# Reordering the per-slot Q pipeline: feature, broadcast and reciprocal placement, and new PSUM areas for the fold, second-norm transposes and next-pair front

A Trainium2 kernel in raw Bass, reviewed for correctness before it was run.

## The reference

~~~python
import numpy as np
import jax
import jax.numpy as jnp
def _softmax(x, axis=-1):
    return jax.nn.softmax(x, axis=axis)
def _gelu(x):
    return jax.nn.gelu(x, approximate=True)
def _silu(x):
    return jax.nn.silu(x)
def _sigmoid(x):
    return jax.nn.sigmoid(x)
def _layernorm(x, axis=-1, eps=1e-05):
    m = jnp.mean(x, axis=axis, keepdims=True)
    v = jnp.var(x, axis=axis, keepdims=True)
    return (x - m) / jnp.sqrt(v + eps)
def _scatter_add(tgt, idx, src, axis=0):
    return tgt.at[idx].add(src)
def _segment_sum(src, seg, n):
    return jax.ops.segment_sum(src, seg, n)
kernel_name = 'mk_conv_attn_hybrid_d2_conv_nchw128_r2_bd0cf8'
def setup_inputs(seed: int=0):
    np.random.seed(seed)
    _w = jnp.asarray
    def _rec_inputs():
        import jax
        import jax.numpy as jnp
        _gk = jax.random.key(seed)
        x = -0.0002023 + 1 * jax.random.normal(jax.random.fold_in(_gk, 1), (16, 64, 56, 56), jnp.float32)
        return x
    x = _rec_inputs()
    def _L0_conv_setup():
        import math
        import jax, jax.numpy as jnp
        import numpy as np
        from jax import lax
        N, C, H, W = (16, 64, 56, 56)
        def _conv(x, w, padding, dilation=(1, 1), groups=1):
            return lax.conv_general_dilated(x, w, window_strides=(1, 1), padding=[(padding[0], padding[0]), (padding[1], padding[1])], rhs_dilation=dilation, dimension_numbers=('NCHW', 'OIHW', 'NCHW'), feature_group_count=groups)
        key = jax.random.key(seed)
        ks = jax.random.split(key, 6)
        x = jax.random.normal(ks[0], (N, C, H, W), jnp.float32)
        w2 = jax.random.normal(ks[1], (C, C, 1, 3), jnp.float32) * 0.05
        p6w = jax.random.normal(ks[2], (1, C, 7, 1), jnp.float32) * 0.02
        w7 = jax.random.normal(ks[3], (C, 1, 1, 5), jnp.float32) * 0.05
        w8 = jax.random.normal(ks[4], (C, 1, 5, 5), jnp.float32) * 0.05
        p9w = jax.random.normal(ks[5], (1, 1, 7, C), jnp.float32) * 0.02
        return {'x': x, 'w2': w2, 'p6w': p6w, 'w7': w7, 'w8': w8, 'p9w': p9w}
    _L0_conv_all = _L0_conv_setup()
    _L0_conv_in = {k: v for k, v in _L0_conv_all.items() if k in ('w2', 'p6w', 'w7', 'w8', 'p9w')}
    del _L0_conv_all
    def _L1_attn_setup():
        import jax, jax.numpy as jnp
        import numpy as np
        B, S, D, H = (4, 2048, 64, 16)
        DH = D * H
        key = jax.random.key(seed)
        ks = jax.random.split(key, 10)
        sc = lambda fan: 1.0 / np.sqrt(fan)
        return {'x': jax.random.normal(ks[0], (B, S, D), jnp.float32), 'mask': jnp.ones((B, S), jnp.bool_), 'wq_w': jax.random.normal(ks[1], (DH, D), jnp.float32) * sc(D), 'wq_b': jax.random.normal(ks[2], (DH,), jnp.float32) * 0.01, 'wk_w': jax.random.normal(ks[3], (DH, D), jnp.float32) * sc(D), 'wk_b': jax.random.normal(ks[4], (DH,), jnp.float32) * 0.01, 'wv_w': jax.random.normal(ks[5], (DH, D), jnp.float32) * sc(D), 'wv_b': jax.random.normal(ks[6], (DH,), jnp.float32) * 0.01, 'dense_w': jax.random.normal(ks[7], (D, DH), jnp.float32) * sc(DH), 'dense_b': jax.random.normal(ks[8], (D,), jnp.float32) * 0.01}
    _L1_attn_all = _L1_attn_setup()
    _L1_attn_in = {k: v for k, v in _L1_attn_all.items() if k in ('mask', 'wq_w', 'wq_b', 'wk_w', 'wk_b', 'wv_w', 'wv_b', 'dense_w', 'dense_b')}
    del _L1_attn_all
    def _L1_ffn_setup():
        import jax, jax.numpy as jnp
        import numpy as np
        B, S, D, E, H, O, K = (256, 1024, 64, 32, 256, 64, 8)
        key = jax.random.key(seed)
        k0, k1, k2, k3 = jax.random.split(key, 4)
        x = jax.random.normal(k0, (B, S, D), dtype=jnp.float32)
        gate_w = jax.random.normal(k1, (E, D), dtype=jnp.float32) * (1.0 / np.sqrt(D))
        gate_b = jnp.zeros((E,), dtype=jnp.float32)
        weight1 = jax.random.uniform(k2, (E, D + 1, H), dtype=jnp.float32, minval=-1.0, maxval=1.0) * (1.0 / np.sqrt(D + 1))
        weight2 = jax.random.uniform(k3, (E, H + 1, O), dtype=jnp.float32, minval=-1.0, maxval=1.0) * (1.0 / np.sqrt(H + 1))
        return {'x': x, 'gate_w': gate_w, 'gate_b': gate_b, 'weight1': weight1, 'weight2': weight2}
    _L1_ffn_all = _L1_ffn_setup()
    _L1_ffn_in = {k: v for k, v in _L1_ffn_all.items() if k in ('gate_w', 'gate_b', 'weight1', 'weight2')}
    del _L1_ffn_all
    return {'x': x, 'L0_conv_w2': _L0_conv_in['w2'], 'L0_conv_p6w': _L0_conv_in['p6w'], 'L0_conv_w7': _L0_conv_in['w7'], 'L0_conv_w8': _L0_conv_in['w8'], 'L0_conv_p9w': _L0_conv_in['p9w'], 'L1_attn_mask': _L1_attn_in['mask'], 'L1_attn_wq_w': _L1_attn_in['wq_w'], 'L1_attn_wq_b': _L1_attn_in['wq_b'], 'L1_attn_wk_w': _L1_attn_in['wk_w'], 'L1_attn_wk_b': _L1_attn_in['wk_b'], 'L1_attn_wv_w': _L1_attn_in['wv_w'], 'L1_attn_wv_b': _L1_attn_in['wv_b'], 'L1_attn_dense_w': _L1_attn_in['dense_w'], 'L1_attn_dense_b': _L1_attn_in['dense_b'], 'L1_ffn_gate_w': _L1_ffn_in['gate_w'], 'L1_ffn_gate_b': _L1_ffn_in['gate_b'], 'L1_ffn_weight1': _L1_ffn_in['weight1'], 'L1_ffn_weight2': _L1_ffn_in['weight2']}
def reference(x, L0_conv_w2, L0_conv_p6w, L0_conv_w7, L0_conv_w8, L0_conv_p9w, L1_attn_mask, L1_attn_wq_w, L1_attn_wq_b, L1_attn_wk_w, L1_attn_wk_b, L1_attn_wv_w, L1_attn_wv_b, L1_attn_dense_w, L1_attn_dense_b, L1_ffn_gate_w, L1_ffn_gate_b, L1_ffn_weight1, L1_ffn_weight2):
    import jax
    import jax.numpy as jnp
    def _L0_conv_ref(x, w2, p6w, w7, w8, p9w):
        import math
        import jax, jax.numpy as jnp
        import numpy as np
        from jax import lax
        N, C, H, W = (16, 64, 56, 56)
        def _conv(x, w, padding, dilation=(1, 1), groups=1):
            return lax.conv_general_dilated(x, w, window_strides=(1, 1), padding=[(padding[0], padding[0]), (padding[1], padding[1])], rhs_dilation=dilation, dimension_numbers=('NCHW', 'OIHW', 'NCHW'), feature_group_count=groups)
        n, c, h, w = x.shape
        xp = jnp.pad(x, ((0, 0), (0, 0), (0, 0), (6, 6)))
        t1 = jnp.stack([xp[..., 2 * k:2 * k + w] for k in range(7)], axis=2)
        t2 = _conv(x, w2, (0, 1))
        t3 = jnp.einsum('nakhw,nbhw->nakb', t1, x) / math.sqrt(h * w)
        t2p = jnp.pad(t2, ((0, 0), (0, 0), (3, 3), (0, 0)))
        t4 = jnp.stack([t2p[:, :, k:k + h, :] for k in range(7)], axis=2)
        t6 = p6w * t3
        t7 = _conv(t2, w7, (0, 2), groups=c)
        t8 = _conv(x, w8, (4, 4), dilation=(2, 2), groups=c)
        t9 = p9w * t6
        t10 = jnp.einsum('nakb,nakhw->nbhw', t9, t4) / math.sqrt(c * 7)
        t11 = t10 - t7
        t12 = t8 - t11
        return t12
    def _L1_attn_ref(x, mask, wq_w, wq_b, wk_w, wk_b, wv_w, wv_b, dense_w, dense_b):
        import jax, jax.numpy as jnp
        import numpy as np
        B, S, D, H = (4, 2048, 64, 16)
        DH = D * H
        b, s, d = x.shape
        h = wq_w.shape[0] // d
        q = (x @ wq_w.T + wq_b).reshape(b, s, h, d)
        k = (x @ wk_w.T + wk_b).reshape(b, s, h, d)
        v = (x @ wv_w.T + wv_b).reshape(b, s, h, d)
        q = jax.nn.elu(q) + 1.0
        k = jax.nn.elu(k) + 1.0
        pos = 1.57 * jnp.arange(s, dtype=x.dtype) / s
        cos = jnp.cos(pos)[None, :, None, None]
        sin = jnp.sin(pos)[None, :, None, None]
        q_cos, q_sin = (q * cos, q * sin)
        k_cos, k_sin = (k * cos, k * sin)
        kv_cos = jnp.einsum('bshx,bshz->bhxz', k_cos, v)
        kv_sin = jnp.einsum('bshx,bshz->bhxz', k_sin, v)
        qkv = jnp.einsum('bshx,bhxz->bshz', q_cos, kv_cos) + jnp.einsum('bshx,bhxz->bshz', q_sin, kv_sin)
        denom = 1.0 / (jnp.einsum('bshd,bhd->bsh', q_cos, k_cos.sum(axis=1)) + jnp.einsum('bshd,bhd->bsh', q_sin, k_sin.sum(axis=1)) + 1e-05)
        o = qkv * denom[..., None]
        concat = o.reshape(b, s, h * d)
        return concat @ dense_w.T + dense_b
    def _L1_ffn_ref(x, gate_w, gate_b, weight1, weight2):
        import jax, jax.numpy as jnp
        import numpy as np
        B, S, D, E, H, O, K = (256, 1024, 64, 32, 256, 64, 8)
        Bn, Sn, Dn = x.shape
        logits = jnp.einsum('bsd,ed->bse', x, gate_w) + gate_b
        probs = jax.nn.softmax(logits, axis=1)
        vals, idx = jax.lax.top_k(probs.transpose(0, 2, 1), K)
        topv = vals.transpose(0, 2, 1)
        topi = idx.transpose(0, 2, 1)
        flat_idx = topi.reshape(Bn, K * E)
        gathered = jnp.take_along_axis(x, flat_idx[:, :, None], axis=1)
        gathered = gathered.reshape(Bn, K, E, Dn)
        pooled = jnp.einsum('bked,bke->bed', gathered, topv)
        ones = jnp.ones((E, Bn, 1), dtype=x.dtype)
        h = jnp.concatenate([pooled.transpose(1, 0, 2), ones], axis=-1)
        h = jax.nn.gelu(jnp.einsum('ebd,edh->ebh', h, weight1), approximate=False)
        h = jnp.concatenate([h, ones], axis=-1)
        out = jnp.einsum('ebh,eho->ebo', h, weight2)
        out = out.transpose(1, 0, 2)
        weighted = jnp.einsum('beo,bke->bkeo', out, topv).reshape(Bn, K * E, O)
        outputs = jnp.zeros((Bn, Sn, O), dtype=x.dtype)
        outputs = outputs.at[jnp.arange(Bn)[:, None], flat_idx].add(weighted)
        return outputs
    def _gn(v, G=32, eps=1e-05):
        B_, C_, H_, W_ = v.shape
        g = v.reshape(B_, G, C_ // G, H_, W_)
        m = jnp.mean(g, axis=(2, 3, 4), keepdims=True)
        s = jnp.var(g, axis=(2, 3, 4), keepdims=True)
        return ((g - m) / jnp.sqrt(s + eps)).reshape(v.shape)
    def _ln_c(v, eps=1e-06):
        m = jnp.mean(v, axis=1, keepdims=True)
        s = jnp.var(v, axis=1, keepdims=True)
        return (v - m) / jnp.sqrt(s + eps)
    def _ln_t(v, eps=1e-05):
        m = jnp.mean(v, axis=-1, keepdims=True)
        s = jnp.var(v, axis=-1, keepdims=True)
        return (v - m) / jnp.sqrt(s + eps)
    def _to_tokens(v):
        B_, C_, H_, W_ = v.shape
        return v.reshape(B_, C_, H_ * W_).transpose(0, 2, 1)
    def _from_tokens(t, like):
        B_, C_, H_, W_ = like.shape
        return t.transpose(0, 2, 1).reshape(B_, C_, H_, W_)
    x = x + _L0_conv_ref(_gn(x), L0_conv_w2, L0_conv_p6w, L0_conv_w7, L0_conv_w8, L0_conv_p9w)
    t = _to_tokens(x)
    t = t + _L1_attn_ref(_ln_t(t), L1_attn_mask, L1_attn_wq_w, L1_attn_wq_b, L1_attn_wk_w, L1_attn_wk_b, L1_attn_wv_w, L1_attn_wv_b, L1_attn_dense_w, L1_attn_dense_b)
    t = t + _L1_ffn_ref(_ln_t(t), L1_ffn_gate_w, L1_ffn_gate_b, L1_ffn_weight1, L1_ffn_weight2)
    x = _from_tokens(t, x)
    return x
_drawn_inputs = setup_inputs
def setup_inputs(seed=0):
    import zlib
    import numpy as np
    out = dict(_drawn_inputs(seed))
    spreads = {'L1_ffn_gate_b': (0.0, 2.0)}
    factors = {'L0_conv_p6w': 8.0,
     'L0_conv_p9w': 8.0,
     'L1_attn_wq_w': 8.0,
     'L1_attn_wq_b': 200.0,
     'L1_attn_wk_w': 4.785,
     'L1_attn_wk_b': 200.0,
     'L1_attn_wv_w': 2.706,
     'L1_attn_wv_b': 5.893,
     'L1_attn_dense_b': 6.16,
     'L1_ffn_gate_w': 8.0,
     'L1_ffn_weight1': 8.0,
     'L1_ffn_weight2': 8.0}
    for name, (base, spread) in spreads.items():
        noise = np.random.default_rng([zlib.crc32(name.encode()), seed]).standard_normal(out[name].shape)
        drawn = base * np.exp(spread * noise) if base else spread * noise
        out[name] = jnp.asarray(drawn.astype(out[name].dtype))
    for name, factor in factors.items():
        out[name] = (out[name] * factor).astype(out[name].dtype)
    return out
~~~

## The kernel before

This version passed the check below.

Parts that the change does not touch are left out, as marked.

~~~python
import math
import concourse.bass as bass
from concourse import mybir
from contextlib import ExitStack
F32, F16, BF16 = mybir.dt.float32, mybir.dt.float16, mybir.dt.bfloat16
ALU = mybir.AluOpType
ACT = mybir.ActivationFunctionType
AX = mybir.AxisListType
P = 128
IMAGES, C, H, W = 16, 64, 56, 56
S = H * W
PAIRS = IMAGES // 2
HEADS = 16
FEAT = HEADS * C
NCHUNK = FEAT // P
ROWS = 8
PIX = ROWS * W
NPIX = S // PIX
TILES = (S + P - 1) // P
LAST = S - (TILES - 1) * P
GROUP = 2 * PIX // P
GROUPS = [(g, min(GROUP, TILES - g)) for g in range(0, TILES, GROUP)]
NG = len(GROUPS)
SUB = PIX // 2
COLGROUP = 8
STEPS = 2 * NPIX
EXPERTS, HIDDEN = 32, 256
PADH, PITCH = H + 8, W + 6
GSIZE = 4 + PADH * PITCH + 8
PADH2, PADW2 = H + 6, W + 4
SPLIT = PITCH // 2
COLS = SPLIT + 6
HALFP = 2 * H
COLGROUPS = [(g, min(COLGROUP, COLS - g)) for g in range(0, COLS, COLGROUP)]
STRIP = 32
TURN = STRIP // 2
STRIPS = P // STRIP
KTILES = 2 * TILES
TAPS = [(8, k) for k in range(25)] + [(7, k) for k in (0, 1, 3, 4)]
PIECES = len(TAPS) * NG
YT_TILES = [None, None, 0, 1]
SUM_TILES = [None, None, 0, 4]
STD_TILE = 8
SCALE_TILES = [None, None, 9, 10]
SPLIT_TILES = [None, None, 11, 12]
UTS_TILES = [None, 2, 13, 15]
DIAGONALS = 8
HALVES = (slice(0, C), slice(C, P))
CORR_SCALE = -1.0 / math.sqrt(S * 7 * C)
FIRST_TAPS = TAPS[:25 - DIAGONALS] + TAPS[25:]
FIRST_PIECES = len(FIRST_TAPS) * NG
STATS_TILE, MEAN_TILE, CENTRE_TILE, VAR_TILE, NORM_TILE = 3, 12, 13, 15, 16
K_PIECES, FRONT_PIECES, Q_PIECES, DRAIN_PIECES = 1, 8, (1, 0, 1, 1), 2
SLOTS = 4 * STEPS
DEN_LAG, SUM_LAG, RB_LAG, OUT_LAG, PARTS_LAG, FOLD_LAG = 4, 5, 8, 9, 13, 18
FOLD_SLOTS = {8 * n + FOLD_LAG: n for n in range(NPIX)}
FRONT_SLOTS = {SLOTS + n: n for n in range(NPIX)}
LN2_SLOTS = {28: 0, 44: 1, 60: 2, 68: 3}
ALL_SLOTS = 69
BACK = 4
LN_EPS, GN_EPS, DEN_EPS = 1e-5, 1e-5, 1e-5
CONV_PARTS = [((2 * g * ROWS, (2 * g + 1) * ROWS), ROWS) for g in range(NG - 1)]
CONV_PARTS += [((H - ROWS, H - ROWS // 2), ROWS // 2)]
def slot_of_step(j, lag):
    return j >= lag and (j - lag) % 4 == 0 and (j - lag) // 4 < STEPS
def tile_rows(t):
    return LAST if t == TILES - 1 else P
class Signal:
    def __init__(self, sem, per_pair, setup=0, unit=1):
        self.sem, self.per, self.setup, self.unit = sem, per_pair, setup, unit
    def first(self, n):
        return self.sem, n * self.unit
    def at(self, pair, n):
        return self.sem, pair * (self.per * self.unit) + (self.setup + n) * self.unit
    def after(self, n):
        return self.sem, (self.setup + PAIRS * self.per + n) * self.unit
def program(nc, x, w2, p6w, w7, w8, p9w, wq_w, wq_b, wk_w, wk_b, wv_w, wv_b, dense_w, dense_b,
            gate_w, gate_b, weight1, weight2, ident_c, avg_c, cst_c, cs_c,
            out, t_keep, w_keep, o_keep):
    ctx = ExitStack()
    with ctx:
        ctx.enter_context(nc.allow_non_contiguous_dma(reason="small weights"))
        def sb(name, shape, dtype=F32):
            return ctx.enter_context(nc.sbuf_tensor(name, shape, dtype))
        def signal(name, per_pair=0, setup=0, unit=1):
            return Signal(ctx.enter_context(nc.semaphore(name)), per_pair, setup, unit)
        arena = sb("arena", [P, S + GSIZE + PADH2 * PADW2])
        X = arena[:, 0:S]
        G = arena[:, S:S + GSIZE]
        def g_window(row, col, rows):
# ... lines 91 to 93 left out
        QSIZE = NCHUNK * PIX
        region = sb("region", [P, COLS * P + 2 * S])
        Q = [region[:, i * QSIZE:(i + 1) * QSIZE].rearrange("p (c n) -> p c n", n=PIX) for i in range(3)]
        UCOL = region[:, 0:COLS * P].rearrange("p (j c) -> p j c", c=P)
        un1 = region[:, 0:TILES * P]
        E = region[:, QSIZE:QSIZE + 2 * FEAT].rearrange("p (b f) -> p b f", b=2)
        AT = [region[:, QSIZE + (2 + i) * FEAT:QSIZE + (3 + i) * FEAT] for i in range(2)]
        KT = region[:, QSIZE + 4 * FEAT:QSIZE + 7 * FEAT].rearrange("p (b f) -> p b f", b=3)
        LG = region[0:C, COLS * P:COLS * P + S]
        WT = region[:, COLS * P:COLS * P + TILES * C].rearrange("p (t e) -> p t e", e=C)
        EW = region[0:C, COLS * P + S:COLS * P + 2 * S]
        Y = sb("Y", [P, S])
        un2 = sb("un2", [P, TILES * P])
        UN = {1: un1.rearrange("p (g c) -> p g c", c=C),
              2: un2[:, :].rearrange("p (g c) -> p g c", c=C)}
        UT = {1: un1.rearrange("p (t c) -> p t c", c=P), 2: un2[:, :].rearrange("p (t c) -> p t c", c=P)}
        SQ = sb("SQ", [P, 2 * GROUP, C])
        UHL = sb("UHL", [P, 2 * TILES, 2, C], F16)
        plane = sb("plane", [P, S])
        UTS = [plane[:, i * S // 2:(i + 1) * S // 2].bitcast(F16) for i in range(2)]
        U2 = plane[:, :]
        small = sb("small", [P, S])
        MW = [small[:, i * FEAT:(1 + i) * FEAT].rearrange("p (c o) -> p c o", o=P) for i in range(2)]
        KK = [small[:, 2 * FEAT + i * NCHUNK * STRIP:2 * FEAT + (i + 1) * NCHUNK * STRIP]
# ... lines 118 to 120 left out
        EQ = sb("EQ", [P, 2, 2, PIX])
        WKH, WKL, WQH, WQL = (sb(n, [P, FEAT], F16) for n in ("WKH", "WKL", "WQH", "WQL"))
        BD = sb("BD", [P, HEADS, P + 2])
# ... lines 124 to 127 left out
        SELB = sb("SELB", [96, 2, HEADS, C], BF16)
        CST = sb("CST", [P, S])
        CS = sb("CS", [P, TILES, 2])
        IDN = sb("IDN", [P, P])
        IDH = sb("IDH", [P, P], F16)
        AVG = sb("AVG", [P, P])
        SEL = sb("SEL", [P, 2, 3, 2, HEADS])
        FOLD = sb("FOLD", [P, C])
        GWT = sb("GWT", [P, C])
        UA = sb("UA", [P, 3, 2, C])
        DS = sb("DS", [P, PIX])
        OS = sb("OS", [P, 2, PIX])
        RR = sb("RR", [96, 3, SUB])
        RS3 = sb("RS3", [96, 2, SUB], BF16)
        PT = sb("PT", [C + 1, EXPERTS, IMAGES])
# ... lines 143 to 145 left out
        DBC = sb("DBC", [P, 1])
        GBC = sb("GBC", [C, 1])
        EPS = sb("EPS", [P, 1])
        NEG1 = sb("NEG1", [P, 1])
        BS = sb("BS", [P, NPIX, 6])
        MV = sb("MV", [P, 8])
        ST = sb("ST", [P, 2, 4, 2 * GROUP])
        MX = sb("MX", [C, 12])
        ps = {a: ctx.enter_context(nc.psum_tensor(f"ps_{a}", [P, 512 * (2 if a in "ABC" else 1)], F32))
              for a in "ABCDE"}
        turn = [0]
        def misc():
            turn[0] += 1
            return "ABC"[turn[0] % 3]
        def front_uses(first=0):
            return [(("t2", n), misc()) for n in range(first, NPIX)]
        def back_uses(routing):
            uses = [(("ucol", g), misc()) for g in range(len(COLGROUPS))]
            uses += [("t3", "D")]
            uses += [(("wt", g), misc()) for g in range(2)] if routing else []
            uses += [("t3t", misc())] + ([("pool", "E")] if routing else [])
            for g in range(NG):
                uses += [(("conv", g), misc())]
                uses += [(("yt", g - 1), misc())] if g in (1, 2) else []
                uses += [(("uts", i, 0), misc()) for i in range(2)] if g == 2 else []
            return uses
        def pair_uses(last):
            uses = []
            for k in range(KTILES):
                uses += [(("kp", k), "AB"[k % 2])]
                uses += [(("yt", YT_TILES.index(k)), "C")] if k in YT_TILES else []
                uses += [(("kv", 0, 0), "C")] if k == 2 else []
                if k in UTS_TILES:
                    uses += [(("uts", i, UTS_TILES.index(k)), "DE"[i]) for i in range(2)]
                uses += [("gmean", "D")] if k == MEAN_TILE and not last else []
                uses += [("gvar", "E")] if k == VAR_TILE and not last else []
                uses += [(("kv", 1, 0), "D"), (("kv", 1, 1), "E")] if k == TILES else []
            uses += [(("m", i, g), misc()) for i in range(2) for g in range(2)]
            for j in range(ALL_SLOTS):
                uses += [(("qp", *divmod(j, 4)), "AB"[j % 2])] if j < SLOTS else []
                uses += [(("fold", FOLD_SLOTS[j]), "C")] if j in FOLD_SLOTS else []
                uses += [(("yt2", LN2_SLOTS[j]), "C")] if j in LN2_SLOTS else []
                uses += [(("rb", *divmod(j - RB_LAG, 4)), "C")] if 0 <= j - RB_LAG < SLOTS else []
                uses += [(("dsum", (j - SUM_LAG) // 4), "E")] if slot_of_step(j, SUM_LAG) else []
                uses += [(("den", (j - 2) // 4), "E")] if slot_of_step(j, 2) else []
                uses += [(("t2", FRONT_SLOTS[j]), "AB"[j % 2])] if j in FRONT_SLOTS and not last else []
                uses += [(("out", (j - OUT_LAG) // 4), "D")] if slot_of_step(j, OUT_LAG) else []
            uses += [(("u2", g), misc()) for g in range(NG)]
            uses += [(("lg", n), misc()) for n in range(NPIX)]
            return uses + ([(("wt", g), misc()) for g in range(2)] + [("pool", "D")] if last
                           else back_uses(True))
        final_uses = [("hid", "A")] + [(("eo", g), "BC"[g % 2]) for g in range(2)]
        final_uses += [(("add", q, n), "ABC"[(q * NPIX + n) % 3]) for q in range(PAIRS) for n in range(NPIX)]
        spans = {
            "setup": [(k, misc()) for k in ("wk", "wq", "wd", "vd", "w2", "gw")]
            + [("gmean", misc()), ("gvar", misc())] + front_uses() + back_uses(False),
            "loop": pair_uses(False), "last": pair_uses(True), "final": final_uses}
        order, base = {}, {}
        count = dict.fromkeys("ABCDE", 0)
        for span, uses in spans.items():
            base[span] = dict(count)
            for key, a in uses:
                count[a] += 1
                order[span, key] = (a, count[a] - base[span][a])
            if span == "loop":
                per_pair = {a: count[a] - base[span][a] for a in "ABCDE"}
                count = {a: base[span][a] + (PAIRS - 1) * per_pair[a] for a in "ABCDE"}
        filled_s = {a: signal(f"ps_{a}_filled") for a in "ABCDE"}
        emptied_s = {a: signal(f"ps_{a}_emptied") for a in "ABCDE"}
        spare = {a: int(a in "DE") for a in "ABCDE"}
        class Here:
            def __init__(self, span, pair=0):
                self.span, self.pair = span, pair
            def value(self, a, n):
                if self.span == "loop":
                    return self.pair * per_pair[a] + (base["loop"][a] + n)
                return base[self.span][a] + n
# ... lines 223 to 251 left out
        x_loaded = signal("x_loaded", 1, unit=16)
        stats = signal("stats", NPIX)
        gn_mean = signal("gn_mean", 1)
        g_ready = signal("g_ready", 1)
# ... lines 256 to 290 left out
        WNAT = {n: v[:, 0:NCHUNK * P].rearrange("p (c s d) -> p c s d", s=2, d=C)
                for n, v in (("k", un2), ("q", region), ("v", plane))}
        WB = {n: v[:, NCHUNK * P:NCHUNK * P + NCHUNK] for n, v in (("k", un2), ("q", region), ("v", plane))}
        DN = Y[0:C, 0:FEAT]
        W2N = Y[:, FEAT:FEAT + 3 * C].rearrange("p (i k) -> p i k", k=3)
        W2B = Y[:, 1216:1216 + 3 * P].rearrange("p (k s i) -> p k s i", k=3, s=2)
        GWB = Y[0:C, 1600:1600 + P]
        P9N = Y[:, 1728:1728 + 7 * C].rearrange("p (k b) -> p k b", k=7)
        DIAG = region[:, COLS * P:COLS * P + DIAGONALS * C].rearrange("p (k c) -> p k c", c=C)
        WDT = Y[:, 2304:2304 + NCHUNK * C].rearrange("p (c o) -> p c o", o=C)
# ... lines 301 to 305 left out
        HID = bd[:, 0:2 * EXPERTS * IMAGES].rearrange("p (a e b) -> p a e b", a=2, b=IMAGES)
        ONES = bd[0:1, 2 * EXPERTS * IMAGES:2 * EXPERTS * IMAGES + IMAGES]
        EO = arena[0:IMAGES, EXPERTS * HIDDEN:EXPERTS * (HIDDEN + C)].rearrange("p (e o) -> p e o", o=C)
        OD = EQ[:, :, :, :].rearrange("p b c n -> p (b c n)")[:, 0:PAIRS * P].rearrange("p (q o) -> p q o", o=P)
        LAST_ORDER = [PAIRS - 1] + list(range(PAIRS - 1))
        lower, upper = slice(0, C), slice(C, P)
        ew = slice(COLS * P + S, COLS * P + 2 * S)
        LT = [Y[:, :], CST[:, :], small[:, 0:S], uhl.bitcast(F32)[:, 0:S], un2[:, 0:S]]
        LW = [EW, region[upper, ew], plane[upper, :], plane[lower, :], arena[lower, 0:S]]
        LFULL = [region[:, ew], region[:, ew], plane[:, :], plane[:, :], arena[:, 0:S]]
        LDUE = [[1], [1], [2, 3], [3], [4], [5], [6, 7], [7]]
# ... lines 317 to 320 left out
        def _(sp):
# ... lines 322 to 344 left out
            def pair_of_images(here):
# ... lines 346 to 351 left out
                else:
                    sp.dma_start(W1S, weight1.rearrange("e d h -> d e h")).then_inc(w1_loaded.sem, 16)
                sp.wait_ge(*here.emptied(("fold", NPIX - 1)))
                passed(sp)
                if here.span == "loop":
# ... lines 357 to 359 left out
            with sp.Fori(0, PAIRS - 1) as pair:
                pair_of_images(Here("loop", pair))
            pair_of_images(Here("last", PAIRS - 1))
            end = Here("final")
            def last_load(k):
# ... lines 365 to 372 left out
            last_load(1)
            for w in Here("last").all_emptied([("lg", n) for n in range(NPIX)]):
                sp.wait_ge(*w)
            last_load(2)
            sp.wait_ge(*w_ready.at(PAIRS - 1, 1))
            last_load(3)
            sp.wait_ge(*Here("last").emptied("pool"))
            for a in range(2):
                sp.dma_start(W2S[:, a], weight2[:, a * P:(a + 1) * P, :].rearrange("e h o -> h e o"))\
# ... lines 382 to 396 left out
            for k in range(PAIRS):
                b, n = last_buffer(k)
                q = LAST_ORDER[k]
                for w in end.all_emptied([("add", k, n) for n in range(NPIX)]):
                    sp.wait_ge(*w)
                sp.dma_start(out_v[q * P:(q + 1) * P, :], LT[b]).then_inc(last_out[b].sem, 16)
                if 2 <= k < PAIRS - BACK + 1:
                    last, turns = last_buffer(k - 1)
                    sp.wait_ge(*last_out[last].after(turns))
                    last_load(k - 1 + BACK)
            for b in range(1 + BACK):
                sp.wait_ge(*last_out[b].after(sum(last_buffer(k)[0] == b for k in range(PAIRS))))
        @block.gpsimd
        def _(pool):
# ... lines 411 to 423 left out
            def pair_of_images(here):
                pair = here.pair
                for k in range(KTILES):
                    i, t = divmod(k, TILES)
                    if i == 0 and t % GROUP == 0:
                        pool.wait_ge(*un1_ready.at(pair, t // GROUP + 1))
                    if k >= 3:
# ... lines 431 to 454 left out
            with pool.Fori(0, PAIRS - 1) as pair:
                pair_of_images(Here("loop", pair))
            pair_of_images(Here("last", PAIRS - 1))
            pool.wait_ge(*Here("last").emptied("pool"))
            pool.memset(OD, 0.0).then_inc(od_zeroed.sem, 1)
        @block.scalar
        def _(act):
# ... lines 462 to 467 left out
            def front(here, chunks):
                for n in chunks:
                    key = ("t2", n)
                    act.wait_ge(*here.filled(key))
                    act.activation(T2[:, 3 + n * ROWS:3 + (n + 1) * ROWS, 2:2 + W],
                                   here.area(key)[:, 0:PIX].rearrange("p (h w) -> p h w", w=W),
                                   ACT.Copy).then_inc(*here.empty(key))
            def tokens(here, which, g):
                key, (t, m) = ({1: "yt", 2: "yt2"}[which], g), GROUPS[g]
                act.wait_ge(*here.filled(key))
                src = here.area(key)[:, 0:m * P].rearrange("p (t c) -> p t c", c=P)
# ... lines 479 to 539 left out
            def pair_of_images(here):
                pair = here.pair
                for k in range(KTILES):
# ... lines 543 to 553 left out
                    if k in UTS_TILES:
                        split_tokens(here, UTS_TILES.index(k))
                    if k == VAR_TILE and here.span == "loop":
                        group_norm(here)
                    if k == TILES + 2:
                        products_out(here, 0)
                products_out(here, 1)
                for j in range(ALL_SLOTS):
                    if j < SLOTS:
                        key = ("qp", *divmod(j, 4))
                        act.wait_ge(*here.filled(key))
                        act.activation(EQ[:, j % 2], here.area(key)[:, :]
                                       .rearrange("p (c n) -> p c n", c=2)[:, :, 0:PIX],
                                       ACT.Exp, bias=NEG1[:, 0:1]).then_inc(eq_ready.sem, 1)
                    if j in LN2_SLOTS:
                        tokens(here, 2, LN2_SLOTS[j])
                    if j - 5 in LN2_SLOTS:
                        deviations(ln2_sums, ln2_std, pair, LN2_SLOTS[j - 5])
                    if here.span == "loop" and j in FRONT_SLOTS:
                        front(here, [FRONT_SLOTS[j]])
                deviations(ln2_sums, ln2_std, pair, NG - 1)
                for g, (t, m) in enumerate(GROUPS):
                    key, n = ("u2", g), min(S - t * P, m * P)
                    act.wait_ge(*here.filled(key))
                    act.activation(U2[:, t * P:t * P + n], here.area(key)[:, 0:n], ACT.Copy)\
                        .then_inc(*here.empty(key))
                for n in range(NPIX):
                    key = ("lg", n)
                    act.wait_ge(*here.filled(key))
# ... lines 583 to 591 left out
            group_norm(start)
            front(start, range(NPIX))
            back(start, 0, False)
            with act.Fori(0, PAIRS - 1) as pair:
                pair_of_images(Here("loop", pair))
            pair_of_images(Here("last", PAIRS - 1))
            end = Here("final")
            act.wait_ge(*end.filled("hid"))
# ... lines 600 to 602 left out
        def _(dve):
# ... lines 604 to 670 left out
            def group_norm(pair, n):
                if n == 0:
                    dve.wait_ge(*x_loaded.at(pair, 1))
                dve.bn_stats(out=BS[:, n, :], in_=X[:, n * PIX:(n + 1) * PIX]).then_inc(stats.sem, 1)
                if n == NPIX - 1:
                    dve.wait_ge(*stats.at(pair, NPIX))
                    passed(dve)
                    dve.bn_aggr(out=MV[:, 0:2], in_=BS[:, :, :]).then_inc(gn_mean.sem, 1)
# ... lines 679 to 691 left out
            def depthwise(here, pair, count):
# ... lines 693 to 695 left out
                for m in range(piece[0], end):
# ... lines 697 to 706 left out
                    else:
                        window, w = T2[:, row + 3:row + rows + 3, k:k + W], W7C
                        if k == 0:
                            for at in here.all_emptied([("t2", n) for n in range(2 * g, min(2 * g + 2, NPIX))]):
                                dve.wait_ge(*at)
                    chunk = X[:, row * W:(row + rows) * W].rearrange("p (h w) -> p h w", w=W)
# ... lines 713 to 746 left out
            def norm_part(here, which, sums, g, part):
# ... lines 748 to 750 left out
                if part == 0:
                    dve.wait_ge(*here.emptied(({1: "yt", 2: "yt2"}[which], g)))
                    link(dve.tensor_reduce(out=st[:, 0], in_=u, axis=AX.X, op=ALU.add))
                    link(dve.tensor_scalar(st[:, 3], st[:, 0], 1.0 / C, None, ALU.mult))
# ... lines 755 to 783 left out
            def routing(here):
                for w in here.all_emptied([("lg", n) for n in range(NPIX)]):
                    dve.wait_ge(*w)
                passed(dve)
# ... lines 788 to 803 left out
            def back(here, pair, before):
                if before is not None:
                    routing(here)
                    depthwise(here, pair, 7)
                    shares(here)
                if before is not None:
                    depthwise(here, pair, PIECES)
                else:
                    depthwise(here, pair, 51)
                taps(here)
                if before is None:
                    depthwise(here, pair, PIECES)
                if before is not None:
                    dve.wait_ge(*t_stored.at(before, 1))
                    pooled(here)
# ... lines 819 to 834 left out
            def head_matrices(here, i):
                for g in range(2):
# ... lines 837 to 845 left out
                    ins.then_inc(*here.empty(key))
            def q_features(here, s, cc):
                n, key = 4 * s + cc, ("qp", s, cc)
                dve.wait_ge(*eq_ready.at(here.pair, n + 1))
# ... lines 850 to 852 left out
                dve.scalar_tensor_tensor(
                    out=Q[s % 3][:, 2 * cc:2 * cc + 2, :], in0=EQ[:, cc % 2], scalar=1.0,
                    in1=here.area(key)[:, :].rearrange("p (c n) -> p c n", c=2)[:, :, 0:PIX],
                    op0=ALU.min, op1=ALU.max).then_inc(*here.empty(key))
            def q_scale(here, s, cc):
                key = ("rb", s, cc)
                q = Q[s % 3][:, 2 * cc:2 * cc + 2, :]
# ... lines 860 to 869 left out
            def den_guard(here, s):
                dve.wait_ge(*here.filled(("dsum", s)))
                dve.tensor_scalar(RR[:, 0], here.area(("dsum", s))[0:96, 0:SUB], DEN_EPS, None, ALU.add)\
                    .then_inc(*here.empty(("dsum", s)))
            def den_reciprocal(here, s):
                dve.wait_ge(*here.emptied(("dsum", s)))
                if s >= 1:
# ... lines 877 to 882 left out
                                  in1=CST[:, n * PIX:(n + 1) * PIX], op=ALU.mult)\
                    .then_inc(*here.empty(("out", s)))
            def out_residual(here, n):
                cut = slice(n * PIX, (n + 1) * PIX)
                dve.wait_ge(*here.filled(("fold", n)))
                dve.scalar_tensor_tensor(out=Y[:, cut], in0=here.area(("fold", n))[:, 0:PIX],
                                         scalar=DBC[:, 0:1], in1=Y[:, cut], op0=ALU.add, op1=ALU.add)\
                    .then_inc(*here.empty(("fold", n)))
            def pair_of_images(here):
                pair = here.pair
                conv = here.span == "loop"
                for k in range(KTILES):
                    k_features(here, k)
                    for g in (2, 3):
                        if 0 <= k - SUM_TILES[g] < 4:
                            norm_part(here, 1, ln1_sums, g, k - SUM_TILES[g])
                    if k in SCALE_TILES:
                        norm1_scale(pair, SCALE_TILES.index(k))
                    if k in SPLIT_TILES:
                        low_part(pair, SPLIT_TILES.index(k))
                    if conv and STATS_TILE <= k < STATS_TILE + NPIX:
                        group_norm(pair + 1, k - STATS_TILE)
                    if conv and k == CENTRE_TILE:
                        group_norm_variance(here)
                    if conv and k == NORM_TILE:
                        group_norm_apply(here)
                    if conv and k > NORM_TILE:
                        depthwise(here, pair + 1, K_PIECES)
                for i in range(2):
                    head_matrices(here, i)
                for j in range(ALL_SLOTS):
                    if slot_of_step(j, PARTS_LAG):
                        out_parts(here, (j - PARTS_LAG) // 4)
                    if j in FOLD_SLOTS:
                        out_residual(here, FOLD_SLOTS[j])
                    if 0 <= j - RB_LAG < SLOTS:
                        q_scale(here, *divmod(j - RB_LAG, 4))
                    if j < SLOTS:
                        q_features(here, *divmod(j, 4))
                    if slot_of_step(j, DEN_LAG):
                        den_parts(here, (j - DEN_LAG) // 4)
                    if slot_of_step(j, SUM_LAG):
                        den_guard(here, (j - SUM_LAG) // 4)
                        den_reciprocal(here, (j - SUM_LAG) // 4)
                    for part in range(4):
                        if j - 1 - part in LN2_SLOTS:
                            norm_part(here, 2, ln2_sums, LN2_SLOTS[j - 1 - part], part)
                    if j - 6 in LN2_SLOTS:
                        norm_scale(2, ln2_std, pair, LN2_SLOTS[j - 6]).then_inc(un2_ready.sem, 1)
                    if conv:
                        depthwise(here, pair + 1, Q_PIECES[j % 4] if j < SLOTS else DRAIN_PIECES)
                norm_sums(here, 2, ln2_sums, NG - 1)
                norm_scale(2, ln2_std, pair, NG - 1).then_inc(un2_ready.sem, 1)
                if conv:
                    depthwise(here, pair + 1, FRONT_PIECES)
                if here.span == "loop":
                    back(here, pair + 1, pair)
                else:
                    routing(here)
                    shares(here)
                    pooled(here)
            for n in range(NPIX):
                group_norm(0, n)
            group_norm_variance(start)
            group_norm_apply(start)
            back(start, 0, None)
            assert links[0] == VSETUP, links[0]
            with dve.Fori(0, PAIRS - 1) as pair:
                links[0] = piece[0] = 0
                now[0] = lambda n: vstep.at(pair, n)
                pair_of_images(Here("loop", pair))
                assert links[0] == VLOOP, links[0]
            links[0] = 0
            now[0] = lambda n: vstep.at(PAIRS - 1, n)
            pair_of_images(Here("last", PAIRS - 1))
            end = Here("final")
            dve.memset(ONES, 1.0).then_inc(ones_ready.sem, 1)
# ... lines 960 to 964 left out
            for k in range(PAIRS):
                b, turns = last_buffer(k)
                if k >= 1:
                    dve.wait_ge(*last_t[b - 1].after(turns))
                for n in range(NPIX):
                    key, cut = ("add", k, n), slice(n * PIX, (n + 1) * PIX)
                    dve.wait_ge(*end.filled(key))
# ... lines 972 to 974 left out
        def _(pe):
# ... lines 976 to 1011 left out
            def front(here, pair, chunks):
                for n in chunks:
                    if n == 0:
                        pe.wait_ge(*g_ready.at(pair, 1))
                    key = ("t2", n)
                    pe.wait_ge(*here.room(key))
                    for k in range(3):
# ... lines 1019 to 1047 left out
            def conv(here, g):
# ... lines 1049 to 1062 left out
                if g == 0:
                    pe.wait_ge(*here.emptied("t3t"))
                    for w in here.all_emptied([("t2", m) for m in range(NPIX)]):
                        pe.wait_ge(*w)
                    passed(pe)
                for k in range(7):
                    ins = quarters(L10[:, k, :], lambda row: T2[:, row + k:row + k + rows, 2:2 + W],
                                   k == 0 and not first, k == 6)
                ins.then_inc(*here.fill(key))
            def to_tokens(here, which, g):
                key, (t, m) = ({1: "yt", 2: "yt2"}[which], g), GROUPS[g]
                pe.wait_ge(*here.room(key))
                passed(pe)
# ... lines 1076 to 1127 left out
            def k_project(here, k):
                key, (i, t) = ("kp", k), divmod(k, TILES)
                r = tile_rows(t)
                if i == 0 and t in [g for g, _ in GROUPS[1:]]:
                    for w in here.all_emptied([("uts", j, t // GROUP) for j in range(2)]):
                        pe.wait_ge(*w)
# ... lines 1134 to 1140 left out
            def k_products(here, k):
                i, t = divmod(k, TILES)
                r = tile_rows(t)
                if t == 0:
# ... lines 1145 to 1148 left out
                for n in range(2):
                    dst = here.area(("kv", 0, 0))[:, n * 512:(n + 1) * 512] if i == 0 \
                        else here.area(("kv", 1, n))[:, :]
                    ins = pe.matmul(dst, UA[0:r, k % 3].rearrange("p s c -> p (s c)"),
                                    KT[0:r, k % 3, n * 512:(n + 1) * 512],
                                    start=t == 0, stop=t == TILES - 1)
                    if t == TILES - 1 and (i or n):
                        ins.then_inc(*here.fill(("kv", i, n if i else 0)))
                if t < TILES - 1:
# ... lines 1158 to 1170 left out
            def q_project(here, s, cc):
                n, i = divmod(s, 2)
                key = ("qp", s, cc)
                pe.wait_ge(*here.room(key))
# ... lines 1175 to 1179 left out
                ins.then_inc(*here.fill(key))
            def q_denominators(here, s, g):
                key, i = ("den", s), s % 2
                if g == 0:
# ... lines 1184 to 1196 left out
            def q_sums(here, s):
# ... lines 1198 to 1204 left out
                ins.then_inc(*here.fill(key))
            def q_broadcast(here, s, cc):
                key = ("rb", s, cc)
                pe.wait_ge(*split_ready.at(here.pair, s + 1))
# ... lines 1209 to 1226 left out
                    ins.then_inc(*here.fill(key))
                else:
                    ins.then_inc(q_used.sem, 1)
            def q_fold(here, n):
                key = ("fold", n)
                pe.wait_ge(*here.emptied(("out", 2 * n + 1)))
                pe.wait_ge(*here.room(key))
                for i in range(2):
                    ins = pe.matmul(here.area(key)[i * C:(i + 1) * C, 0:PIX], FOLD[:, :], OS[:, i],
                                    start=True, stop=True)
                ins.then_inc(*here.fill(key))
            def pair_of_images(here):
                pair = here.pair
                for w in here.all_before():
                    pe.wait_ge(*w)
                for k in range(KTILES + 2):
                    if k < KTILES:
                        k_project(here, k)
                    if k in YT_TILES:
                        to_tokens(here, 1, YT_TILES.index(k))
                    if k >= 2:
                        k_products(here, k - 2)
                    if k in UTS_TILES:
                        split_tokens(here, pair, UTS_TILES.index(k))
                    if here.span == "loop" and k == MEAN_TILE:
                        group_norm(here, pair + 1, "gmean")
                    if here.span == "loop" and k == VAR_TILE:
                        group_norm(here, pair + 1, "gvar")
                for i in range(2):
                    head_matrices(here, i)
                for j in range(ALL_SLOTS):
                    scaled, late = 0 <= j - RB_LAG < SLOTS, j in FOLD_SLOTS or j in LN2_SLOTS
                    if j < SLOTS:
                        q_project(here, *divmod(j, 4))
                    if j in FOLD_SLOTS:
                        q_fold(here, FOLD_SLOTS[j])
                    if j in LN2_SLOTS:
                        to_tokens(here, 2, LN2_SLOTS[j])
                    if scaled and not late:
                        q_broadcast(here, *divmod(j - RB_LAG, 4))
                    if slot_of_step(j, SUM_LAG):
                        q_sums(here, (j - SUM_LAG) // 4)
                    if slot_of_step(j, 2):
                        q_denominators(here, (j - 2) // 4, 0)
                    if slot_of_step(j, DEN_LAG):
                        q_denominators(here, (j - DEN_LAG) // 4, 1)
                    if here.span == "loop" and j in FRONT_SLOTS:
                        front(here, pair + 1, [FRONT_SLOTS[j]])
                    if 0 <= j - OUT_LAG < SLOTS:
                        q_output(here, *divmod(j - OUT_LAG, 4))
                    if scaled and late:
                        q_broadcast(here, *divmod(j - RB_LAG, 4))
                for g, (t, m) in enumerate(GROUPS):
                    key = ("u2", g)
                    pe.wait_ge(*un2_ready.at(pair, g + 1))
                    pe.wait_ge(*here.room(key))
                    passed(pe)
                    for a in range(m):
                        r = tile_rows(t + a)
                        ins = pe.transpose(here.area(key)[:, a * P:a * P + r], UT[2][0:r, t + a, :],
                                           IDN[0:r, 0:r])
                    ins.then_inc(*here.fill(key))
                for w in here.all_emptied([("u2", g) for g in range(NG)]):
                    pe.wait_ge(*w)
                for n in range(NPIX):
                    key = ("lg", n)
                    pe.wait_ge(*here.room(key))
                    pe.matmul(here.area(key)[0:C, 0:PIX], GWT[:, :], U2[:, n * PIX:(n + 1) * PIX],
                              start=True, stop=True).then_inc(*here.fill(key))
                if here.span == "loop":
                    back(here, pair + 1, True)
                else:
                    routing_weights(here)
                    pool_tokens(here)
            group_norm(start, 0, "gmean")
            group_norm(start, 0, "gvar")
            front(start, 0, range(NPIX))
            back(start, 0, False)
            with pe.Fori(0, PAIRS - 1) as pair:
                pair_of_images(Here("loop", pair))
            pair_of_images(Here("last", PAIRS - 1))
            end = Here("final")
            pe.wait_ge(*w1_loaded.after(1))
            pe.wait_ge(*end.room("hid"))
            pe.wait_ge(*Here("last").emptied("pool"))
            for e in range(EXPERTS):
                for a in range(2):
# ... lines 1314 to 1330 left out
            for k in range(PAIRS):
                b = last_buffer(k)[0]
                for due in LDUE[k]:
                    source, turns = last_buffer(due)
                    pe.wait_ge(*last_w[source - 1].after(turns))
                for n in range(NPIX):
                    key = ("add", k, n)
                    pe.wait_ge(*end.room(key))
# ... lines 1339 to 1341 left out
VSETUP = 63
VLOOP = 53
LOW = -3.0e38
_INS = ["x", "L0_conv_w2", "L0_conv_p6w", "L0_conv_w7", "L0_conv_w8", "L0_conv_p9w", "L1_attn_wq_w",
# ... lines 1346 to 1360 left out
def kernel(**inputs):
# ... lines 1362 to 1370 left out
    for name, a in arrays.items():
        args.append(nc.dram_tensor(name, a.shape, mybir.dt.from_np(a.dtype), kind="ExternalInput").ap())
    args.append(nc.dram_tensor("out", (IMAGES, C, H, W), F32, kind="ExternalOutput").ap())
    args.append(nc.dram_tensor("t_keep", (IMAGES * C, S), F32, kind="Internal").ap())
    args.append(nc.dram_tensor("w_keep", (IMAGES * EXPERTS, S), F32, kind="Internal").ap())
    args.append(nc.dram_tensor("o_keep", (IMAGES, EXPERTS, C), F32, kind="Internal").ap())
# ... lines 1377 to 1380 left out
~~~

## The change

The change tightens the software pipeline of the linear-attention Q phase. Feature evaluation moves one slot behind its projection and the reciprocal one slot behind its guard. Broadcasts run early in every PE slot, and the first half of the denominators runs last. To keep PSUM area C for the reciprocal broadcasts alone, the fold goes to E, the second LayerNorm's transposes go to A, and the front convolution swaps its A/B parity. The LN2 slots move one earlier, which saves a slot per pair.

~~~diff
--- before.py
+++ after.py
@@ -51,13 +51,13 @@
 FIRST_PIECES = len(FIRST_TAPS) * NG
 STATS_TILE, MEAN_TILE, CENTRE_TILE, VAR_TILE, NORM_TILE = 3, 12, 13, 15, 16
 K_PIECES, FRONT_PIECES, Q_PIECES, DRAIN_PIECES = 1, 8, (1, 0, 1, 1), 2
 SLOTS = 4 * STEPS
-DEN_LAG, SUM_LAG, RB_LAG, OUT_LAG, PARTS_LAG, FOLD_LAG = 4, 5, 8, 9, 13, 18
+DEN_LAG, SUM_LAG, RECIP_LAG, RB_LAG, OUT_LAG, PARTS_LAG, FOLD_LAG = 4, 5, 6, 8, 9, 13, 18
 FOLD_SLOTS = {8 * n + FOLD_LAG: n for n in range(NPIX)}
-FRONT_SLOTS = {SLOTS + n: n for n in range(NPIX)}
-LN2_SLOTS = {28: 0, 44: 1, 60: 2, 68: 3}
-ALL_SLOTS = 69
+FRONT_SLOTS = {SLOTS + 1 + n: n for n in range(NPIX)}
+LN2_SLOTS = {27: 0, 43: 1, 59: 2, 67: 3}
+ALL_SLOTS = 68
 BACK = 4
 LN_EPS, GN_EPS, DEN_EPS = 1e-5, 1e-5, 1e-5
 CONV_PARTS = [((2 * g * ROWS, (2 * g + 1) * ROWS), ROWS) for g in range(NG - 1)]
 CONV_PARTS += [((H - ROWS, H - ROWS // 2), ROWS // 2)]
@@ -182,14 +182,14 @@
                 uses += [(("kv", 1, 0), "D"), (("kv", 1, 1), "E")] if k == TILES else []
             uses += [(("m", i, g), misc()) for i in range(2) for g in range(2)]
             for j in range(ALL_SLOTS):
                 uses += [(("qp", *divmod(j, 4)), "AB"[j % 2])] if j < SLOTS else []
-                uses += [(("fold", FOLD_SLOTS[j]), "C")] if j in FOLD_SLOTS else []
-                uses += [(("yt2", LN2_SLOTS[j]), "C")] if j in LN2_SLOTS else []
+                uses += [(("fold", FOLD_SLOTS[j]), "E")] if j in FOLD_SLOTS else []
+                uses += [(("yt2", LN2_SLOTS[j]), "A")] if j in LN2_SLOTS else []
                 uses += [(("rb", *divmod(j - RB_LAG, 4)), "C")] if 0 <= j - RB_LAG < SLOTS else []
                 uses += [(("dsum", (j - SUM_LAG) // 4), "E")] if slot_of_step(j, SUM_LAG) else []
                 uses += [(("den", (j - 2) // 4), "E")] if slot_of_step(j, 2) else []
-                uses += [(("t2", FRONT_SLOTS[j]), "AB"[j % 2])] if j in FRONT_SLOTS and not last else []
+                uses += [(("t2", FRONT_SLOTS[j]), "BA"[j % 2])] if j in FRONT_SLOTS and not last else []
                 uses += [(("out", (j - OUT_LAG) // 4), "D")] if slot_of_step(j, OUT_LAG) else []
             uses += [(("u2", g), misc()) for g in range(NG)]
             uses += [(("lg", n), misc()) for n in range(NPIX)]
             return uses + ([(("wt", g), misc()) for g in range(2)] + [("pool", "D")] if last
@@ -910,21 +910,22 @@
                         depthwise(here, pair + 1, K_PIECES)
                 for i in range(2):
                     head_matrices(here, i)
                 for j in range(ALL_SLOTS):
+                    if 1 <= j <= SLOTS:
+                        q_features(here, *divmod(j - 1, 4))
                     if slot_of_step(j, PARTS_LAG):
                         out_parts(here, (j - PARTS_LAG) // 4)
+                    if 0 <= j - RB_LAG < SLOTS:
+                        q_scale(here, *divmod(j - RB_LAG, 4))
                     if j in FOLD_SLOTS:
                         out_residual(here, FOLD_SLOTS[j])
-                    if 0 <= j - RB_LAG < SLOTS:
-                        q_scale(here, *divmod(j - RB_LAG, 4))
-                    if j < SLOTS:
-                        q_features(here, *divmod(j, 4))
                     if slot_of_step(j, DEN_LAG):
                         den_parts(here, (j - DEN_LAG) // 4)
                     if slot_of_step(j, SUM_LAG):
                         den_guard(here, (j - SUM_LAG) // 4)
-                        den_reciprocal(here, (j - SUM_LAG) // 4)
+                    if slot_of_step(j, RECIP_LAG):
+                        den_reciprocal(here, (j - RECIP_LAG) // 4)
                     for part in range(4):
                         if j - 1 - part in LN2_SLOTS:
                             norm_part(here, 2, ln2_sums, LN2_SLOTS[j - 1 - part], part)
                     if j - 6 in LN2_SLOTS:
@@ -1254,29 +1255,26 @@
                         group_norm(here, pair + 1, "gvar")
                 for i in range(2):
                     head_matrices(here, i)
                 for j in range(ALL_SLOTS):
-                    scaled, late = 0 <= j - RB_LAG < SLOTS, j in FOLD_SLOTS or j in LN2_SLOTS
                     if j < SLOTS:
                         q_project(here, *divmod(j, 4))
+                    if 0 <= j - RB_LAG < SLOTS:
+                        q_broadcast(here, *divmod(j - RB_LAG, 4))
                     if j in FOLD_SLOTS:
                         q_fold(here, FOLD_SLOTS[j])
                     if j in LN2_SLOTS:
                         to_tokens(here, 2, LN2_SLOTS[j])
-                    if scaled and not late:
-                        q_broadcast(here, *divmod(j - RB_LAG, 4))
                     if slot_of_step(j, SUM_LAG):
                         q_sums(here, (j - SUM_LAG) // 4)
-                    if slot_of_step(j, 2):
-                        q_denominators(here, (j - 2) // 4, 0)
                     if slot_of_step(j, DEN_LAG):
                         q_denominators(here, (j - DEN_LAG) // 4, 1)
                     if here.span == "loop" and j in FRONT_SLOTS:
                         front(here, pair + 1, [FRONT_SLOTS[j]])
                     if 0 <= j - OUT_LAG < SLOTS:
                         q_output(here, *divmod(j - OUT_LAG, 4))
-                    if scaled and late:
-                        q_broadcast(here, *divmod(j - RB_LAG, 4))
+                    if slot_of_step(j, 2):
+                        q_denominators(here, (j - 2) // 4, 0)
                 for g, (t, m) in enumerate(GROUPS):
                     key = ("u2", g)
                     pe.wait_ge(*un2_ready.at(pair, g + 1))
                     pe.wait_ge(*here.room(key))
~~~

## The check

The check is the build for the chip, then a run in the instruction-level simulator with its race detector on. The run must end, and the outputs must be finite and agree with the reference within bounds. The ways it can end:

A. it passes
B. a data race: two accesses to the same memory (SBUF, PSUM or DRAM) that nothing orders, a PSUM bank conflict among them
C. a semaphore race: a wait that different increments can meet, or an increment or clear that is not ordered with a wait and can change what the wait sees
D. deadlock or hang: instructions wait on each other for ever, whether the build finds the cycle, the simulator stops, or the run times out
E. NaN or inf turns up in an output or on the way
F. wrong values: finite, but they differ from the reference by more than the check allows
G. a read of memory that was never written or still holds another tile's data, or an access out of bounds
H. the build refuses the kernel: no space, an operand or instruction that the hardware rules do not allow, or a check of the builder such as low-precision accumulation
I. the chip stops the program with an error

## The review, before the run

Numbers used: S=3136, PIX=448, NPIX=7, SLOTS=56. Folds fall in slots 18, 26, 34, 42, 50, 58, 66. LN2 now falls in 27, 43, 59, 67. Front falls in 57..63.

**Y between `out_residual` and `to_tokens(2, g)` (least trusted).**
- DVE writes `Y[:, cut]` in `out_residual`. PE reads Y for group g, which needs folds 2g and 2g+1, or only fold 6 when g=3 (tile 21 starts at pixel 2688 = 6*448).
- The waits shown in `to_tokens` are `pe.wait_ge(*here.room(key))` and then `passed(pe)`. The call site adds none. In the `u2` transposes too, `passed` follows the last wait, so a later hidden wait on the fold is unlikely.
- Before the change, fold and yt2 both used C. Room for yt2 therefore required every earlier C use to be emptied, including the fold, and `out_residual` does that emptying. The Y dependence rode on the shared area.
- Now fold is in E and yt2 in A, so room for yt2 speaks only of A.
 - g=0, slot 27: A's previous use is qp 26, emptied by `q_features(26)` in DVE slot 27. That follows `out_residual(1)` in DVE slot 26, so it is ordered by DVE program order.
 - g=1, slot 43: the same holds with qp 42 and fold 3.
 - g=2, slot 59: qp ended at 55. A's previous use is t2 of slot 57, emptied by ACT (in the last pair it is qp 54). Fold 5 is in slot 58. The only recent DVE signal PE takes is rb 50, through `q_broadcast(51)`. `q_scale(50)` now runs before `out_residual(5)` in that slot, so it proves nothing.
 - g=3, slot 67: A's previous use is t2 of slot 63 (in the last pair, yt2 of slot 59), again emptied by ACT. PE issues `q_fold(6)` in slot 66, has no rb, out or front work left, and goes straight to transposing Y[:, 2688:3136]. DVE is only then adding fold 6 into those columns.
- Nothing orders this read and write of Y. It happens in the first loop trip and in the last pair.

**Order of uses per PSUM area.**
- A: qp even, yt2 odd, t2 in 57/59/61/63. In slot 59 the list, PE and ACT all put yt2 before t2.
- B: qp odd, then t2 in 58/60/62. C: rb only.
- E: dsum at 4s+1, fold then den at 4s+2, second den half at 4s+4. PE now issues den half 0 last in its slot, after the fold, so the open accumulation is never interrupted.
- The fold is 448 columns and fits E's one bank. yt2 needs 896 columns and A has 1024.

**Deadlock.**
- PE `q_project(j)` needs `q_features(j-2)`, in DVE slot j-1.
- Den half 0 needs qp (s,1), emptied at the head of DVE slot 4s+2, and the fold emptied later in that slot. Both need only earlier PE work.
- Den half 1 needs `q_features(s,3)` at the head of DVE slot 4s+4.
- `q_broadcast(s,0)` in slot 4s+8 needs the reciprocal from slot 4s+6.
- `q_output(s,0)` needs `out_parts(s-1)` in DVE slot 4s+9, filled in PE slot 4s+8. No cycle found.

**Buffers.**
- EQ[j%2]: `exp(j)` follows the fill of qp j, which needs qp j-2 emptied, also across a yt2 between them.
- Q[s%3]: features are written at 4s+1+cc, after `q_output(s-3,cc)` at 4s-3+cc.
- RR[:,0]: guard at 4s+5, reciprocal at 4s+6, next guard at 4s+9. The reciprocal waits on `emptied(("dsum", s))`.
- OS: fold n-1 in slot 8n+10 precedes `out_parts(2n)` in slot 8n+13.

**Counts.**
- `range(1, 57)` covers all 56 feature calls. The last reciprocal is at 4*13+6=58.
- Norm parts for g=2 end in slot 63 and its scale is in 65. g=3 is finished after the loop.
- One slot fewer moves two depthwise pieces later, and the later calls run to PIECES.
- SP's wait on fold 6 follows the new area through `here.emptied`.

**Numerics and shapes.** Arithmetic is unchanged. If the race went unreported, g=3 would normalise Y without its attention term.

Chances: A 9%, B 80%, C 2%, D 3%, E 1%, F 3%, G 1%, H 1%, I 0%.
Forecast: B.

## The result

The version failed with a data race.

~~~text
RaceCondition: Single-core race (core 0)
READ(Y) without proper synchronization with prior op WRITE(Y) which is DVE instruction #564, but this READ is only synchronized with DVE instructions through #563.
Prior Instruction I-4090 : DVE TensorScalarPtr wait:S[ps_E_filled]>=R[DVE_tmp_4087] out=[dt.float32@Y_set+2240:[[3136, 128], [1, 448]]] in=[dt.float32@ps_E_set:[[512, 128], [1, 448]], dt.float32@DBC_set:[[1, 128], [1, 1]], dt.float32@Y_set+2240:[[3136, 128], [1, 448]]] op0=AluOpType.add reverse0=False op1=AluOpType.add reverse1=False apply_transpose=False is_tensor_scalar_addr=False is_scalar_tensor_tensor=True is_tensor_tensor_scan=False negate_second_output=False  update:S[ps_E_emptied]++1
Current Instruction I-8071 :  PE Matmult out=[dt.float32@ps_A_set+384:[[1024, 128], [1, 128]]] in=[dt.float32@IDN_set:[[128, 128], [1, 128]], dt.float32@Y_set+2176:[[3136, 128], [1, 128]]] start_tensor_calc=True stop_tensor_calc=True is_transpose=True tile_size=(128, 128) tile_position=(0, 0) 
Prior Instruction Traceback:
  File 
~~~

## The repair

A later version passed the same check. Against the failing version:

~~~diff
--- before.py
+++ after.py
@@ -182,19 +182,19 @@
                 uses += [(("kv", 1, 0), "D"), (("kv", 1, 1), "E")] if k == TILES else []
             uses += [(("m", i, g), misc()) for i in range(2) for g in range(2)]
             for j in range(ALL_SLOTS):
                 uses += [(("qp", *divmod(j, 4)), "AB"[j % 2])] if j < SLOTS else []
                 uses += [(("fold", FOLD_SLOTS[j]), "E")] if j in FOLD_SLOTS else []
                 uses += [(("yt2", LN2_SLOTS[j]), "A")] if j in LN2_SLOTS else []
                 uses += [(("rb", *divmod(j - RB_LAG, 4)), "C")] if 0 <= j - RB_LAG < SLOTS else []
                 uses += [(("dsum", (j - SUM_LAG) // 4), "E")] if slot_of_step(j, SUM_LAG) else []
                 uses += [(("den", (j - 2) // 4), "E")] if slot_of_step(j, 2) else []
-                uses += [(("t2", FRONT_SLOTS[j]), "BA"[j % 2])] if j in FRONT_SLOTS and not last else []
+                uses += [(("t2", FRONT_SLOTS[j]), "AB"[j % 2])] if j in FRONT_SLOTS and not last else []
                 uses += [(("out", (j - OUT_LAG) // 4), "D")] if slot_of_step(j, OUT_LAG) else []
             uses += [(("u2", g), misc()) for g in range(NG)]
             uses += [(("lg", n), misc()) for n in range(NPIX)]
             return uses + ([(("wt", g), misc()) for g in range(2)] + [("pool", "D")] if last
                            else back_uses(True))
         final_uses = [("hid", "A")] + [(("eo", g), "BC"[g % 2]) for g in range(2)]
         final_uses += [(("add", q, n), "ABC"[(q * NPIX + n) % 3]) for q in range(PAIRS) for n in range(NPIX)]
         spans = {
             "setup": [(k, misc()) for k in ("wk", "wq", "wd", "vd", "w2", "gw")]
@@ -1257,18 +1257,19 @@
                     head_matrices(here, i)
                 for j in range(ALL_SLOTS):
                     if j < SLOTS:
                         q_project(here, *divmod(j, 4))
                     if 0 <= j - RB_LAG < SLOTS:
                         q_broadcast(here, *divmod(j - RB_LAG, 4))
                     if j in FOLD_SLOTS:
                         q_fold(here, FOLD_SLOTS[j])
                     if j in LN2_SLOTS:
+                        pe.wait_ge(*here.emptied(("fold", min(2 * LN2_SLOTS[j] + 1, NPIX - 1))))
                         to_tokens(here, 2, LN2_SLOTS[j])
                     if slot_of_step(j, SUM_LAG):
                         q_sums(here, (j - SUM_LAG) // 4)
                     if slot_of_step(j, DEN_LAG):
                         q_denominators(here, (j - DEN_LAG) // 4, 1)
                     if here.span == "loop" and j in FRONT_SLOTS:
                         front(here, pair + 1, [FRONT_SLOTS[j]])
                     if 0 <= j - OUT_LAG < SLOTS:
                         q_output(here, *divmod(j - OUT_LAG, 4))
~~~

## Which parts matter

Each of these was run through the same check:

- only the part of the repair at lines 191 to 191 (from `uses += [(("t2", FRONT_SLOTS[j]), "BA"[j % 2])] if j in FRONT_SLOTS an`) of the failing version: failed with a data race, as before
- only the part of the repair at lines 1266 to 1266 (from `to_tokens(here, 2, LN2_SLOTS[j])`) of the failing version: passed the check

## Why

**The lines.** The change moves the fold to another PSUM area with `uses += [(("fold", FOLD_SLOTS[j]), "E")]`. It moves the second-norm transposes with `uses += [(("yt2", LN2_SLOTS[j]), "A")]`. `to_tokens` waits on `pe.wait_ge(*here.room(key))`, and its call site adds no wait for the fold.

**What the message names.**
- The write covers Y from column 2240 for 448 columns. Since 5*448 = 2240, it is `out_residual` for fold 5, issued in DVE slot 8*5+18 = 58.
- The read covers Y from column 2176 for 128 columns. Since 17*128 = 2176, it is token tile 17.
- GROUP is 2*448/128 = 7, so group 2 holds tiles 14 to 20. Tile 17 is its fourth, which matches the output at `ps_A_set+384`. The reader is therefore yt2 of group 2, in PE slot 59.
- Tiles 14 to 16 end at column 2175, inside fold 4. Tile 17 is the first to touch fold 5.

**Why it was ordered before.** Fold and yt2 were both in C, whose uses are counted in sequence.
- Group 2 then ran in slot 60. The C use before it was rb 51, emptied by `q_scale` in DVE slot 59, after `out_residual(5)` in slot 58.
- For group 3 in slot 68, the previous C use was fold 6 itself.

The wait for PSUM room thus also carried the dependence through Y.

**Why it is not ordered now.**
- Before group 2, the last A use in the loop is t2 of slot 57, because `"BA"[j % 2]` gives A for odd slots. ACT empties that.
- The last feature call, `q_features(55)`, is in DVE slot 56, too early to cover slot 58.
- PE also issues `q_broadcast(51)` in slot 59, ahead of the transposes. By the order of uses in C it needs rb 50 emptied, and `q_scale(50)` does that in DVE slot 58.
- The change puts `q_scale` before `out_residual` in a slot, so that signal comes just before the write to Y. This fits "only synchronized with DVE instructions through #563" against #564, although the instruction numbers cannot be counted from the printed code.

Groups 0 and 1 stay ordered. A's previous uses there are qp 26 and qp 42, emptied by `q_features` at the head of DVE slots 27 and 43, after folds 1 and 3. Group 3 has the same gap by the code: `q_fold(6)` is in slot 66, its transposes are in slot 67, and A was last emptied by ACT. The message does not show group 3.

**The repair.** The added line is `pe.wait_ge(*here.emptied(("fold", min(2 * LN2_SLOTS[j] + 1, NPIX - 1))))`. It waits for folds 1, 3, 5 and 6 for groups 0 to 3. Each is the last fold whose columns the group reads, and `out_residual` itself signals it. That is a true ordering of write before read, so it cures the fault.

That part alone passed. Restoring `"AB"[j % 2]` for t2 alone still failed with a data race, so the t2 parity alone does not cure it, and the repair does not need it. With that parity A's previous use is t2 of slot 58, which ACT also empties.

**Not settled.** The report names neither the loop trip nor the span. The wait on a register, `R[DVE_tmp_4087]`, suggests the loop body. The last pair has the same gap by the code, since A was last used by qp 54, but no report shows it. Restoring the old order of `out_residual` and `q_scale` might hide group 2, but not group 3 (not run).

## On a chip

It would do harm on a chip when PE runs ahead: group 2 could transpose columns of Y before the folded attention output is added, so the second norm and the routing after it would use stale tokens and give wrong numbers without an error. This rests on the code and on the Trainium skill's architecture overview, which says the engines run in parallel and that unsynchronised access to the same memory is a real hazard; how often the timing would go wrong is not shown.

## The review in hindsight

The review named the cause and the letter. The step that decided it was to ask what the `room` wait had been proving besides room: "The Y dependence rode on the shared area." It then took each group with slot numbers instead of stopping at group 0, where A still happens to give the order.

For group 2 it found the one recent DVE signal, rb 50, and saw that "`q_scale(50)` now runs before `out_residual(5)` in that slot, so it proves nothing." The report fits this: synchronised through #563, with the write at #564.

One sentence, sound by the code, goes further than the report confirms: "It happens in the first loop trip and in the last pair." The missing order in both follows from the code, but the message prints no trip and shows nothing of the last pair. The closing remark on wrong values speaks of group 3 only, while the reported read is in group 2.

## What to carry to other kernels

When a buffer use moves to another PSUM area, list what the old wait for room proved about other memory, because a shared area can carry an SBUF dependence that no line states. Check every use separately with slot numbers: here two groups kept their order by luck of the neighbouring uses and, by the code, the other two lost it. State such a dependence by waiting on the signal of the instruction that writes the data; that single wait passed here, while changing the area rotation alone did not. When two calls inside a slot swap places, ask again which of them a later signal covers.
